# A change to a kernel

A Trainium2 kernel in raw Bass. Each change is traced through the code before it is run; then its result is given, and at the end why.

## The inputs

From the reference program:

~~~python
kernel_name = 'mk_recurrent_d1_jaxref_r8_c19768'
_drawn_inputs = setup_inputs
def setup_inputs(seed: int=0):
    np.random.seed(seed)
    _w = jnp.asarray
    def _L0_attn_setup():
        import jax, jax.numpy as jnp
        import numpy as np
        B, S, E, H = (2, 256, 256, 16)
        NOPE, ROPE, VD = (128, 64, 128)
        QH = NOPE + ROPE
        LORA = 64
        ROPE_THETA = 10000.0
        EPS = 1e-06
        def _rope(xp, cos, sin):
            d2 = xp.shape[-1] // 2
            x1, x2 = (xp[..., :d2], xp[..., d2:])
            return jnp.concatenate([x1 * cos - x2 * sin, x2 * cos + x1 * sin], axis=-1)
        key = jax.random.key(seed)
        ks = jax.random.split(key, 5)
        sd = lambda n: 1.0 / np.sqrt(n)
        return {'x': jax.random.normal(ks[0], (B, S, E), jnp.float32), 'wq': jax.random.normal(ks[1], (E, H * QH), jnp.float32) * sd(E), 'wkv_a': jax.random.normal(ks[2], (E, LORA + ROPE), jnp.float32) * sd(E), 'wkv_b': jax.random.normal(ks[3], (LORA, H * (NOPE + VD)), jnp.float32) * sd(LORA), 'wo': jax.random.normal(ks[4], (H * VD, E), jnp.float32) * sd(H * VD), 'kv_norm_scale': jnp.ones((LORA,), jnp.float32)}
    _L0_attn_in = _L0_attn_setup()
    def _L0_ffn_setup():
        import jax, jax.numpy as jnp
        import numpy as np
        HIDDEN = 256
        INTER = 704
        B, S = (2, 256)
        def _ternary(key, shape):
            return jax.random.randint(key, shape, -1, 2).astype(jnp.float32)
        key = jax.random.key(seed)
        ks = jax.random.split(key, 7)
        x = jax.random.normal(ks[0], (B, S, HIDDEN), dtype=jnp.float32)
        gate_w = _ternary(ks[1], (INTER, HIDDEN))
        up_w = _ternary(ks[2], (INTER, HIDDEN))
        down_w = _ternary(ks[3], (HIDDEN, INTER))
        gate_s = jax.random.uniform(ks[4], (INTER,), minval=0.01, maxval=0.1, dtype=jnp.float32)
        up_s = jax.random.uniform(ks[5], (INTER,), minval=0.01, maxval=0.1, dtype=jnp.float32)
        down_s = jax.random.uniform(ks[6], (HIDDEN,), minval=0.01, maxval=0.1, dtype=jnp.float32)
        return {'x': x, 'gate_w': gate_w, 'up_w': up_w, 'down_w': down_w, 'gate_s': gate_s, 'up_s': up_s, 'down_s': down_s}
    _L0_ffn_in = _L0_ffn_setup()
    _d = {'L0_attn_x': _L0_attn_in['x'], 'L0_attn_wq': _L0_attn_in['wq'], 'L0_attn_wkv_a': _L0_attn_in['wkv_a'], 'L0_attn_wkv_b': _L0_attn_in['wkv_b'], 'L0_attn_wo': _L0_attn_in['wo'], 'L0_attn_kv_norm_scale': _L0_attn_in['kv_norm_scale'], 'L0_ffn_gate_w': _L0_ffn_in['gate_w'], 'L0_ffn_up_w': _L0_ffn_in['up_w'], 'L0_ffn_down_w': _L0_ffn_in['down_w'], 'L0_ffn_gate_s': _L0_ffn_in['gate_s'], 'L0_ffn_up_s': _L0_ffn_in['up_s'], 'L0_ffn_down_s': _L0_ffn_in['down_s']}
    _x0 = _d['L0_attn_x']
    _d['L0_attn_x'] = jax.random.normal(jax.random.fold_in(jax.random.key(seed), 1), (1, 2048, 256), dtype=_x0.dtype)
    del _x0
    return _d
def setup_inputs(seed=0):
    import zlib
    import numpy as np
    out = dict(_drawn_inputs(seed))
    spreads = {'L0_attn_kv_norm_scale': (1.0, 0.6)}
    factors = {'L0_ffn_up_s': 2.809}
    for name, (base, spread) in spreads.items():
        noise = np.random.default_rng([zlib.crc32(name.encode()), seed]).standard_normal(out[name].shape)
        drawn = base * np.exp(spread * noise) if base else spread * noise
        out[name] = jnp.asarray(drawn.astype(out[name].dtype))
    for name, factor in factors.items():
        out[name] = (out[name] * factor).astype(out[name].dtype)
    return out
~~~

## The kernel

This version passes the check below. Parts that the changes do not touch are left out, as marked.

~~~python
from contextlib import ExitStack
import concourse.bass as bass
import concourse.mybir as mybir
F32 = mybir.dt.float32
F32R = mybir.dt.float32r
F16 = mybir.dt.float16
BF16 = mybir.dt.bfloat16
ALU = mybir.AluOpType
ACT = mybir.ActivationFunctionType
AX = mybir.AxisListType
P = 128
S, E = 2048, 256
H, NOPE, ROPE, VD, LORA = 16, 128, 64, 128, 64
INTER = 704
EPS_LN, EPS_RMS = 1e-5, 1e-6
SCALE = float((NOPE + ROPE) ** -0.5)
MASKED = -3.0e38
NT = S // P
KE = E // P
BANK = 512
BLK = BANK // P
NG = NT // BLK
PAIRS = H // 2
QW = 2 * (NOPE + ROPE)
KVW = 2 * (NOPE + VD)
IT = -(-INTER // P)
SBANKS = 5
VW = 2 * LORA + 1
HALF = NT // 2
LAG = 2
PU = 2 * HALF
NU = PAIRS * PU
# ... lines 33 to 45 stand in the diff
def banks(u, m):
    n1 = -(-width(u, 1) // BANK)
    return (range(0, 2), range(2, 2 + n1), range(2 + n1, SBANKS))[m]
SPLIT, BY_ACT, BY_DVE = "split", "act", "dve"
# ... lines 50 to 61 left out
    def after(self, kind, name):
        return self.counts[self.at[name]][kind]
class Steps:
    def __init__(self, names):
        self.names = names
        self.index = {n: i + 1 for i, n in enumerate(names)}
# ... lines 68 to 106 stand in the diff
        else:
            jobs += [(name, pair + 1) for name in JOBS_NEXT.get(k, ())]
# ... lines 109 to 122 left out
def after(kind, name):
    return slots_of(name).after(kind, name)
GROUP_ORDER = (3, 0, 2, 1)
def rope(g):
    return [f"rope{g}.{i}" for i in range(3)]
def side(h, g):
    return [f"{h}{g}hi", f"{h}{g}lo"]
# ... lines 130 to 163 stand in the diff
def group_no(g, pair):
    return NG * pair + GROUP_ORDER.index(g)
def scores_through(u, m=2):
    return 3 * u + m + 1
# ... lines 168 to 174 stand in the diff
        def sem(name):
            return ctx.enter_context(nc.semaphore(name))
        def sb(name, shape, dt=F32, where=ctx):
            return where.enter_context(nc.sbuf_tensor(name, shape, dt))
        xT_hi = sb("xT_hi", [P, KE, S], F32R)
        xT_lo = sb("xT_lo", [P, KE, S], F32R)
        acc = sb("acc", [P, NT, E])
        ident = sb("ident", [P, P])
# ... lines 183 to 205 stand in the diff
        wkva_sb = ub("wkva_sb", [P, KE, P])
# ... lines 207 to 213 stand in the diff
        sq = ub("sq", [P, BLK, LORA])
        krope_c = ub("krope_c", [P, NT, ROPE])
        krope_s = ub("krope_s", [P, NT, ROPE])
        krot = ub("krot", [P, NT, ROPE])
# ... lines 218 to 221 left out
        rstd = ub("rstd", [P, NT])
# ... lines 223 to 227 left out
        prob12 = ab("prob12", [P, 2, W12])
        hl0 = ab("hl0", [P, 2, 2 * W0], F16)
# ... lines 230 to 244 stand in the diff
        mask = ab("mask", [P, P], BF16)
        identb = ab("identb", [P, P], BF16)
# ... lines 247 to 253 left out
        up_raw = fb("up_raw", [P, 2, IT, E])
        down_raw = fb("down_raw", [P, KE, IT * P])
        up_scale = fb("up_scale", [P, 2, IT])
# ... lines 257 to 268 left out
        ffn.close()
        s_ps = ctx.enter_context(nc.psum_tensor("s_ps", [P, SBANKS, BANK], F32))
# ... lines 271 to 277 stand in the diff
        pool_done = sem("pool_done")
        dve_setup = sem("dve_setup")
# ... lines 280 to 286 stand in the diff
        turned0, turned12 = [[sem(f"turned{m}_even"), sem(f"turned{m}_odd")] for m in ("0", "12")]
        pv_done, recip_done, norm_done = sem("pv_done"), sem("recip_done"), sem("norm_done")
        ffn_loaded = sem("ffn_loaded")
# ... lines 290 to 295 left out
        def f32(ap):
            return ap.bitcast(F32)
# ... lines 298 to 300 left out
        def slot_bank(name):
            if name in SETUP.at:
                return setup_bank(SETUP.at[name])
            return slot_ps[:, MAIN.at[name] % 2, :]
# ... lines 305 to 322 left out
        def _(sp):
# ... lines 324 to 333 left out
            def load_ffn():
# ... lines 335 to 340 left out
                for w, src in enumerate((gate_s, up_s)):
                    with nc.allow_non_contiguous_dma(reason="scales, one value to a partition"):
                        sp.dma_start(up_scale[:, w, 0:whole], src[0:whole * P].rearrange("(t p) -> p t", p=P)).then_inc(ffn_loaded, 16)
                        sp.dma_start(up_scale[0:rest, w, whole:whole + 1], src[whole * P:INTER].rearrange("(p o) -> p o", o=1)).then_inc(ffn_loaded, 16)
# ... lines 345 to 364 stand in the diff
            def turn_first(u):
                sp.wait_ge(pool_done, POOL.after(("low", u)))
# ... lines 367 to 369 left out
            def turn_rest(u):
                sp.wait_ge(lo_dve, 2 * u + 2)
                if u >= 2:
                    sp.wait_ge(pv_done, scores_through(u - 2, 2))
# ... lines 374 to 401 stand in the diff
            yv = out[0].rearrange("(t p) d -> p t d", p=P)
            for u in range(2 * NG):
                sp.wait_ge(y_done, u + 1)
# ... lines 405 to 408 left out
        def _(pe_eng):
# ... lines 410 to 421 left out
            def exact(out_ap, parts):
                n = 3 * len(parts)
                i = 0
                for a_hi, a_lo, b_hi, b_lo in parts:
                    for a, b in ((a_hi, b_hi), (a_hi, b_lo), (a_lo, b_hi)):
                        last = nc.tensor.matmul(out_ap, a, b, start=(i == 0), stop=(i == n - 1))
                        i += 1
                return last
            def x_tile(t):
                return [(xT_hi[:, k, t * P:(t + 1) * P], xT_lo[:, k, t * P:(t + 1) * P]) for k in range(KE)]
            def prep_job(name, pair):
# ... lines 433 to 439 left out
                elif name == "wkvT":
                    pe_eng.wait_ge(pool_done, POOL.after(("wkvs", pair)))
                    for i in range(4):
                        last = nc.tensor.transpose(ps[:, i * P:(i + 1) * P], wkvs[:, i * P:(i + 1) * P], ident[:])
# ... lines 444 to 464 stand in the diff
                if name == "wvo":
                    pe_eng.wait_ge(wo_loaded, 16 * (pair + 1))
                    for h in range(2):
                        last = nc.tensor.matmul(ps[:, 0:E], wvT[:, pair % 2, h, :], wo_sb[:, h, :], start=(h == 0), stop=(h == 1))
                    last.then_inc(slot_ready, 1)
# ... lines 470 to 478 stand in the diff
                    for i, j in enumerate((2 * half + 1, 2 * half)):
                        c = slice(j * P, (j + 1) * P)
                        last = exact(ps[:, i * E:(i + 1) * E], [(oT_hi[:, c], oT_lo[:, c], wvo_hi[:], wvo_lo[:])])
# ... lines 482 to 496 left out
            def job(name):
                if name in FFN_PREP:
                    ffn_job(name)
                elif name[0].startswith("out") or name[0] == "wvo":
                    out_job(*name)
# ... lines 502 to 526 stand in the diff
                mm.then_inc(scores_ready, 1)
            def weigh(u, m):
                pe_eng.wait_ge(turned_sem(u, m), turned_count(u))
# ... lines 530 to 541 left out
            def setup_job(name):
# ... lines 543 to 549 left out
                elif name[0] == "kv":
                    pe_eng.wait_ge(wkva_done, 2)
                    pe_eng.wait_ge(dve_freed, after("dve", ("xT", n, KE - 1)))
# ... lines 553 to 563 stand in the diff
                nc.tensor.transpose(o_ps[:, 0:P], ident[:], ident[:])
            for name in SETUP_ORDER:
# ... lines 566 to 619 left out
        def _(act):
            def copy(dst, src):
                return nc.scalar.activation(dst, src, ACT.Copy)
            def slot_of(name):
                act.wait_ge(slot_ready, after("ready", name))
                return slot_bank(name)
            def prep_job(name, pair):
# ... lines 627 to 629 left out
                elif name == "wkvT":
                    blocks = ps.rearrange("p (h v c) -> p h v c", h=2, v=2)
                    copy(wkT[:], blocks[:, :, 0, 0:LORA])
# ... lines 633 to 653 stand in the diff
                elif name.startswith("outT"):
                    copy(oT_hi[:], slot_of((name, pair))).then_inc(hi_done, 1)
            def ffn_job(name):
# ... lines 657 to 663 stand in the diff
                    copy(upT_hi[:, w, k, half * c:(half + 1) * c], ps[:, 0:c]).then_inc(hi_done, 1)
# ... lines 665 to 691 left out
            for name in SETUP_ORDER:
                if name[0] == "xT":
                    _, n, k = name
                    copy(xT_hi[:, k, n * BANK:(n + 1) * BANK], slot_of(name)).then_inc(hi_done, 1)
                elif name[0] == "kv":
# ... lines 697 to 704 stand in the diff
                if u < NU:
# ... lines 706 to 742 left out
        def _(dve):
            steps = [0]
            def then_wait(instruction):
                steps[0] += 1
                instruction.then_inc(dve_setup, 1)
                dve.wait_ge(dve_setup, steps[0])
            def lo_of(name, dst, hi, cols=slice(0, BANK)):
# ... lines 750 to 762 stand in the diff
                    return
# ... lines 764 to 781 left out
            def job(name):
                if name in FFN_PREP:
                    ffn_job(name)
                elif name[0].startswith("out") or name[0] == "wvo":
# ... lines 786 to 793 stand in the diff
                dve.wait_ge(scores_ready, scores_through(u, m))
# ... lines 795 to 801 left out
            def prob_low(u, m):
                w = width(u, m)
                both = halves_of(u, m)
                dve.wait_ge(prob_hi, scores_through(u, m))
# ... lines 806 to 819 stand in the diff
                for t in range(BLK * n, BLK * n + BLK):
                    last = nc.vector.bn_stats(stat[:, t, :], acc[:, t, :])
# ... lines 822 to 842 left out
            def values_and_keys(n):
                tiles = slice(BLK * n, BLK * n + BLK)
                dve.wait_ge(pool_done, POOL.after(f"rms{n}"))
                then_wait(nc.vector.tensor_tensor(kn[:, tiles, :], kraw[:, tiles, 0:LORA],
# ... lines 847 to 864 stand in the diff
            normalise_x(1)
            dve.wait_ge(consts_loaded, 64)
# ... lines 867 to 881 left out
            squares(2)
# ... lines 883 to 897 stand in the diff
                if u >= LAG + 1:
# ... lines 899 to 902 left out
                if u <= NU:
# ... lines 904 to 909 stand in the diff
                    row_max(u + 1, 2)
            def finish(u):
                tiles = slice(2 * u, 2 * u + 2)
# ... lines 913 to 933 left out
        def _(pool):
            def run(name, issue, *waits):
                value = POOL.after(name)
                if value > 1:
                    pool.wait_ge(pool_done, value - 1)
                for s, n in waits:
                    pool.wait_ge(s, n)
                issue().then_inc(pool_done, 1)
            def tt(dst, a, b, op):
                return lambda: nc.gpsimd.tensor_tensor(dst, a, b, op)
            def memset(ap, value):
                return lambda: nc.gpsimd.memset(ap, value)
# ... lines 946 to 956 stand in the diff
            def rope_step(name, pair):
                g, i = int(name[4]), int(name[6])
                n = group_no(g, pair)
# ... lines 960 to 981 stand in the diff
                elif name == "up_scale_zero":
                    run(name, memset(up_scale[:], 0.0))
                elif name == "down_zero":
                    run(name, memset(down_raw[:, :, INTER:IT * P], 0.0))
                elif name == "down_scaled":
# ... lines 987 to 1015 left out
            def key_scale(n):
                c = slice(BLK * n, BLK * n + BLK)
                run(f"rms{n}", tt(rms[:, c], ms_eps[:, c], minus_half[:], ALU.pow), (ms_ready, n + 1))
            def rotate_key(n):
# ... lines 1020 to 1026 stand in the diff
            run("ident", lambda: nc.gpsimd.affine_select(out=ident[:], in_=ident[:], compare_op=ALU.not_equal, fill=1.0,
                                                         base=0, pattern=[[-1, P]], channel_multiplier=1))
# ... lines 1029 to 1043 left out
            rotate_key(1)
            for name in rope(3):
# ... lines 1046 to 1055 stand in the diff
                    step(name)
            for j in range(NG * IT):
# ... lines 1058 to 1083 left out
        args.append(nc.dram_tensor(name, (P, S), F32, kind="ExternalInput").ap())
# ... lines 1085 to 1088 left out
~~~

## The check

Each version is built for the chip and then run in the instruction-level simulator with its race detector on. The run must end, and the outputs must be finite and agree with the reference within bounds. A version can fail by a data race, a semaphore race, a deadlock, NaN or inf, wrong values, a read of memory that it has not written, or a refusal by the build. The simulator fills memory that was never written with NaN and refuses most reads of bytes that still belong to an earlier tile.

## Change 1, to the kernel above

~~~diff
--- before.py
+++ after.py
@@ -33,13 +33,15 @@
 W0 = HALF * P
 W12 = (HALF + 1) * P
 TILE_ORDER = [t for k in range(HALF) for t in (NT - 1 - k, k)]
+def step_of(u):
+    return u % PU // 2
 def tile_of(u, m):
-    k = u % HALF
+    k = step_of(u)
     return k if m == 2 else NT - 1 - k
 def head_of(u):
-    return u // HALF % 2
+    return u % 2
 def width(u, m):
-    k = u % HALF
+    k = step_of(u)
     return (W0, (HALF - k) * P, (k + 1) * P)[m]
 def first_key(m):
     return W0 if m == 1 else 0
@@ -68,39 +70,32 @@
     def after(self, name):
         return self.index[name]
 SETUP_ORDER = [("xT", 0, 0), ("xT", 0, 1), ("xT", 1, 0), ("xT", 1, 1), ("kv", 0), ("wqT", 0), ("xT", 2, 0), ("xT", 2, 1), ("kv", 1),
-               ("wkvT", 0), ("xT", 3, 0), ("xT", 3, 1), ("pe3", 0), ("kv", 2), ("wabs", 0), ("kv", 3), ("K", 0, "B"), ("K", 0, "A"),
-               ("pe0", 0), ("lat3", 0), ("K", 1, "B"), ("K", 1, "A"), ("lat0", 0), ("K", 2, "B"), ("K", 2, "A"),
-               ("K", 3, "B"), ("K", 3, "A")]
+               ("wkvT", 0), ("xT", 3, 0), ("xT", 3, 1), ("kv", 2), ("wabs", 0), ("kv", 3), ("qA3", 0), ("qB3", 0), ("K", 0), ("K", 1),
+               ("qA0", 0), ("K", 2), ("qB0", 0), ("K", 3)]
 WARM_UP = 44
 SETUP_BANKS = 6
 KIND = {"wqT": BY_ACT, "wkvT": BY_ACT, "wabs": SPLIT, "wvo": SPLIT, "xT": SPLIT, "K": SPLIT, "kv": BY_ACT}
-KIND.update({f"pe{g}": BY_ACT for g in range(NG)})
-KIND.update({f"lat{g}": SPLIT for g in range(NG)})
+KIND.update({f"q{h}{g}": SPLIT for h in "AB" for g in range(NG)})
 KIND.update({f"outT{q}": SPLIT for q in range(NG)})
 KIND.update({f"outP{q}{h}": BY_DVE for q in range(NG) for h in "ab"})
 FFN_UP = [("up", w, k, half) for w in range(2) for k in range(KE) for half in range(2)]
 FFN_DOWN = [("down", i) for i in range(IT // 2)]
 FFN_PREP = FFN_UP + FFN_DOWN
 KIND.update({"up": SPLIT, "down": SPLIT})
-JOBS_BEFORE = {0: ["outP0a", "outP0b"], 1: ["outT1"], 3: ["outP1a", "outP1b"], 4: ["outT2"], 6: ["outP2a", "outP2b"],
-               7: ["outT3"], 9: ["outP3a"], 10: ["outP3b"]}
-JOBS_OWN = {10: ["wvo"], 14: ["outT0"]}
-JOBS_NEXT = {2: ["wqT"], 5: ["pe3"], 7: ["wkvT"], 8: ["pe0"], 9: ["wabs"], 11: ["pe2", "lat3"], 12: ["lat0"], 13: ["pe1"],
-             14: ["lat2"], 15: ["lat1"]}
-JOBS_FIRST = {-1: ["pe2"], 0: ["pe1", "lat2"], 1: ["lat1"]}
-JOBS_OWN_LAST = {10: ["wvo"], 12: ["outT0"], 14: ["outP0a", "outP0b"]}
-FFN_COUNT = {7: 1, 8: 2, 9: 1, 11: 2, 12: 1, 13: 2, 15: 2}
-OUT_LAST = [(name, PAIRS - 1) for name in ("outT1", "outP1a", "outP1b", "outT2", "outP2a", "outP2b", "outT3", "outP3a", "outP3b")]
+JOBS_BEFORE = {2: ["outT3"], 4: ["outP3a", "outP3b"]}
+JOBS_OWN = {0: ["qA2"], 1: ["qB2"], 2: ["qA1"], 3: ["qB1"], 5: ["wvo"], 6: ["outT0"], 7: ["outP0a", "outP0b"], 10: ["outT1"],
+            12: ["outP1a", "outP1b"], 14: ["outT2"], 15: ["outP2a", "outP2b"]}
+JOBS_NEXT = {3: ["wqT"], 5: ["wkvT"], 6: ["wabs"], 8: ["qA3"], 9: ["qB3"], 10: ["qA0"], 11: ["qB0"]}
+FFN_COUNT = {8: 1, 9: 2, 10: 1, 11: 2, 13: 2, 14: 1, 15: 2}
+OUT_LAST = [(name, PAIRS - 1) for name in ("outP2a", "outP2b", "outT3", "outP3a", "outP3b")]
 def jobs_at(u):
     pair, k = divmod(u, PU)
     jobs = []
-    if u in JOBS_FIRST:
-        jobs += [(name, 0) for name in JOBS_FIRST[u]]
     if 0 <= u < NU:
         last = pair == PAIRS - 1
         if pair > 0:
             jobs += [(name, pair - 1) for name in JOBS_BEFORE.get(k, ())]
-        jobs += [(name, pair) for name in (JOBS_OWN_LAST if last else JOBS_OWN).get(k, ())]
+        jobs += [(name, pair) for name in JOBS_OWN.get(k, ()) if (name, pair) not in OUT_LAST]
         if last:
             done = sum(n for i, n in FFN_COUNT.items() if i < k)
             jobs += FFN_PREP[done:done + FFN_COUNT.get(k, 0)]
@@ -130,34 +125,23 @@
 POOL_KEY = [[f"rms{n}"] + [f"kr{n}.{i}" for i in range(6)] for n in range(NG)]
 POOL_W = ["wpe_hi", "wpe_lo", "wkvs"]
 POOL_SETUP = ["half", "ones", "ident0", "ident", "wkvs0", "wvT0", "v1", "identb", "mask0", "mask"] + [
-    f"rstd{n}" for n in range(NG)] + [(w, 0) for w in POOL_W] + POOL_KEY[0] + POOL_KEY[1] + [(r, 0) for r in rope(3)] + POOL_KEY[2] + [
-    (r, 0) for r in rope(0)] + POOL_KEY[3]
-POOL_NEXT = {2: ["wpe_hi"], 3: ["wpe_lo"], 4: ["wkvs"], 7: rope(3)[:2], 8: [rope(3)[2], "A3hi"], 9: ["A3lo"], 10: rope(0)[:2],
-             11: [rope(0)[2], "A0hi"], 12: ["A0lo", "B3hi"], 13: ["B3lo", rope(2)[0]], 14: rope(2)[1:], 15: side("A", 2) + ["B0hi"]}
-POOL_OWN = {0: ["B0lo", rope(1)[0]], 1: rope(1)[1:], 2: side("A", 1), 3: side("B", 2), 4: side("B", 1)}
-POOL_FIRST = {0: side("B", 3) + side("B", 0), 1: rope(2), 2: side("A", 2) + rope(1)[:1], 3: rope(1)[1:] + side("A", 1),
-              5: side("B", 2), 6: side("B", 1)}
-POOL_NEXT_FIRST = {4: POOL_W}
-POOL_OWN_LAST = {0: ["B0lo", rope(1)[0]], 1: rope(1)[1:], 2: side("A", 1), 3: side("B", 2), 4: side("B", 1)}
-POOL_FFN = {4: ["up_zero", "up_scale_zero", "down_zero"], 6: ["up_scaled0"], 7: ["up_scaled1"], 8: ["down_scaled"]}
+    f"rstd{n}" for n in range(NG)] + [(w, 0) for w in POOL_W] + POOL_KEY[0] + POOL_KEY[1] + [(r, 0) for r in rope(3)] + POOL_KEY[2] + POOL_KEY[3] + [
+    (r, 0) for r in rope(0)] + [(r, 0) for r in side("B", 3) + side("B", 0)]
+POOL_NEXT = {1: ["wkvs"], 6: ["wpe_hi"], 7: ["wpe_lo"], 10: rope(3)[:1], 11: rope(3)[1:] + ["A3hi"], 12: ["A3lo", rope(0)[0], "B3hi"],
+             13: ["B3lo"] + rope(0)[1:], 14: side("A", 0), 15: side("B", 0)}
+POOL_OWN = {2: rope(2)[:1], 3: rope(2)[1:] + ["A2hi"], 4: ["A2lo", rope(1)[0], "B2hi"], 5: ["B2lo"] + rope(1)[1:], 6: side("A", 1),
+            7: side("B", 1)}
+POOL_FFN = {6: ["up_zero", "up_scale_zero", "down_zero"], 8: ["up_scaled0", "up_scaled1"], 9: ["down_scaled"]}
+ROPE_B_OWN, ROPE_B_NEXT = {4: 2, 6: 1}, {12: 3, 14: 0}
 def steps_at(u):
     pair, k = divmod(u, PU)
     last = pair == PAIRS - 1
-    own = POOL_FIRST if pair == 0 else POOL_OWN_LAST if last else POOL_OWN
-    steps = [(name, pair) for name in own.get(k, ())]
+    steps = [(name, pair) for name in POOL_OWN.get(k, ())]
     if last:
         steps += POOL_FFN.get(k, [])
     else:
-        late = {**{i: n for i, n in POOL_NEXT.items() if i > 4}, **POOL_NEXT_FIRST} if pair == 0 else POOL_NEXT
-        steps += [(name, pair + 1) for name in late.get(k, ())]
+        steps += [(name, pair + 1) for name in POOL_NEXT.get(k, ())]
     return steps
-TABLES_AT = {}
-for u in range(NU):
-    for name in steps_at(u):
-        if not isinstance(name, str) and name[0].startswith("rope") and name[0].endswith(".1"):
-            n = NG * name[1] + GROUP_ORDER.index(int(name[0][4])) + 1
-            if n < NG * PAIRS:
-                TABLES_AT[u + 1] = GROUP_ORDER[n % NG], n // NG
 POOL = Steps(POOL_SETUP + [name for u in range(NU) for name in [("low", u)] + steps_at(u)])
 def query_cols(g):
     return slice(g * BANK, (g + 1) * BANK)
@@ -168,7 +152,7 @@
 def queries_free(head, g, pair):
     if pair == 0:
         return 0
-    return scores_through((pair - 1) * PU + head * HALF + (HALF // 2 if g in (3, 0) else HALF) - 1)
+    return scores_through((pair - 1) * PU + (PU // 2 if g in (3, 0) else PU) - 2 + head)
 def mla_gated_ffn_kernel(nc, x, wq, wkv_a, wkv_b, wo, kv_scale, gate_w, up_w, down_w, gate_s, up_s,
                          down_s, cos_in, sin_in, cosT_in, sinT_in, out):
     with ExitStack() as ctx:
@@ -183,23 +167,29 @@
         attn = ExitStack()
         def ab(name, shape, dt=F32):
             return sb(name, shape, dt, attn)
-        cosT = ab("cosT", [P, BANK])
-        sinT = ab("sinT", [P, BANK])
+        cosT = ab("cosT", [P, S])
+        sinT = ab("sinT", [P, S])
         q_pe = ab("q_pe", [P, BANK])
         q_swap = ab("q_swap", [P, BANK])
         pe = ab("pe", [P, 2, BANK])
+        pe_b = ab("pe_b", [LORA, 2, BANK])
         wq_sb = ab("wq_sb", [P, KE, QW])
-        wpe_hi = ab("wpe_hi", [P, KE, 2, ROPE], F32R)
-        wpe_lo = ab("wpe_lo", [P, KE, 2, ROPE], F32R)
+        wc_hi = ab("wc_hi", [P, KE, 2, P], F32R)
+        wc_lo = ab("wc_lo", [P, KE, 2, P], F32R)
         wqT = ab("wqT", [P, 2, KE, P])
         wkvs = ab("wkvs", [P, KVW])
         wkT = ab("wkT", [P, 2, LORA])
-        QA_hi, QA_lo = ab("QA_hi", [P, S], F32R), ab("QA_lo", [P, S], F32R)
-        KA_hi, KA_lo = ab("KA_hi", [P, S], F32R), ab("KA_lo", [P, S], F32R)
-        KB_hi, KB_lo = ab("KB_hi", [P, S], F32R), ab("KB_lo", [P, S], F32R)
-        QB_hi, QB_lo = ab("QB_hi", [P, S], F32R), ab("QB_lo", [P, S], F32R)
-        Q_hi, Q_lo = [QA_hi, QB_hi], [QA_lo, QB_lo]
-        K_hi, K_lo = [KA_hi, KB_hi], [KA_lo, KB_lo]
+        wvT = ab("wvT", [P, 2, 2, P])
+        wo_sb = ab("wo_sb", [P, 2, E])
+        Q_hi, Q_lo = [[None, None], [None, None]], [[None, None], [None, None]]
+        for part, groups in enumerate(("30", "21")):
+            for head in range(2):
+                Q_hi[head][part] = ab(f"Q{'AB'[head]}{groups}_hi", [P, 2, BANK], F32R)
+                Q_lo[head][part] = ab(f"Q{'AB'[head]}{groups}_lo", [P, 2, BANK], F32R)
+        K_hi, K_lo = ab("K_hi", [P, S], F32R), ab("K_lo", [P, S], F32R)
+        def queries(q, head, g):
+            i = GROUP_ORDER.index(g)
+            return q[head][i // 2][:, i % 2, :]
         setup = ExitStack()
         def ub(name, shape, dt=F32):
             return sb(name, shape, dt, setup)
@@ -207,7 +197,7 @@
         wkva_hi = ub("wkva_hi", [P, KE, P], F32R)
         wkva_lo = ub("wkva_lo", [P, KE, P], F32R)
         kraw = ub("kraw", [P, NT, P])
-        kcat = ub("kcat", [P, NT, 3 * LORA])
+        kcat = ub("kcat", [P, NT, 2 * LORA])
         kn = ub("kn", [P, NT, LORA])
         cos_sb = ub("cos_sb", [P, NT, ROPE // 2])
         sin_sb = ub("sin_sb", [P, NT, ROPE // 2])
@@ -230,15 +220,11 @@
         hl12 = ab("hl12", [P, 2, 2 * W12], F16)
         pT0 = ab("pT0", [P, 2, 2 * HALF, P], F16)
         pT12 = ab("pT12", [P, 2, 2 * (HALF + 1), P], F16)
-        o_pair = ab("o_pair", [P, NT, P])
+        o_tiles = ab("o_tiles", [P, 2, BLK, P])
         oT_hi = ab("oT_hi", [P, BANK], F32R)
         oT_lo = ab("oT_lo", [P, BANK], F32R)
         v = ab("v", [P, NT, VW + 1], F16)
         ones = ab("ones", [P, 1])
-        wvT = ab("wvT", [P, 2, 2, P])
-        wo_sb = ab("wo_sb", [P, 2, E])
-        wabs_hi = ab("wabs_hi", [P, KE, P], F32R)
-        wabs_lo = ab("wabs_lo", [P, KE, P], F32R)
         wvo_hi = ab("wvo_hi", [P, E], F32R)
         wvo_lo = ab("wvo_lo", [P, E], F32R)
         scale_sb = ab("scale_sb", [LORA, 1])
@@ -271,7 +257,8 @@
         slot_ps = ctx.enter_context(nc.psum_tensor("slot_ps", [P, 2, BANK], F32))
         o_ps = ctx.enter_context(nc.psum_tensor("o_ps", [P, BANK], F32))
         x_loaded = [sem(f"x_loaded{n}") for n in range(NG)]
-        consts_loaded, tables_loaded = sem("consts_loaded"), sem("tables_loaded")
+        consts_loaded = sem("consts_loaded")
+        tables_loaded = [sem(f"tables_loaded{g}") for g in range(NG)]
         wq_loaded, wkv_loaded, wo_loaded = sem("wq_loaded"), sem("wkv_loaded"), sem("wo_loaded")
         slot_ready, hi_done = sem("slot_ready"), sem("hi_done")
         act_freed, dve_freed = sem("act_freed"), sem("dve_freed")
@@ -280,7 +267,7 @@
         xn_done, kcat_done, wkva_done = sem("xn_done"), sem("kcat_done"), sem("wkva_done")
         var_ready, ms_ready = sem("var_ready"), sem("ms_ready")
         queries_split = sem("queries_split")
-        swapped = sem("swapped")
+        swapped, rope_b = sem("swapped"), sem("rope_b")
         scores_ready, part_done, max_ready = sem("scores_ready"), sem("part_done"), sem("max_ready")
         exp_done, prob_hi = sem("exp_done"), sem("prob_hi")
         lo_dve = sem("lo_dve")
@@ -345,20 +332,17 @@
                 sp.dma_start(down_raw[:, :, 0:INTER], down_w.rearrange("(k p) i -> p k i", p=P)).then_inc(ffn_loaded, 16)
                 with nc.allow_non_contiguous_dma(reason="scales, one value to a partition"):
                     sp.dma_start(down_scale[:], down_s.rearrange("(k p) -> p k", p=P)).then_inc(ffn_loaded, 16)
-            def load_tables(g, pair):
-                n = group_no(g, pair)
-                if n >= 1:
-                    before = GROUP_ORDER[(n - 1) % NG], (n - 1) // NG
-                    sp.wait_ge(pool_done, POOL.after((f"rope{before[0]}.1", before[1])))
-                sp.dma_start(cosT[:], cosT_in[:, query_cols(g)]).then_inc(tables_loaded, 16)
-                sp.dma_start(sinT[:], sinT_in[:, query_cols(g)]).then_inc(tables_loaded, 16)
+            def load_tables(g):
+                sp.dma_start(cosT[:, query_cols(g)], cosT_in[:, query_cols(g)]).then_inc(tables_loaded[g], 16)
+                sp.dma_start(sinT[:, query_cols(g)], sinT_in[:, query_cols(g)]).then_inc(tables_loaded[g], 16)
             def swap(g, pair):
                 half = ROPE // 2
-                sp.wait_ge(act_freed, after("act", (f"pe{g}", pair)))
+                sp.wait_ge(hi_done, after("hi", (f"qB{g}", pair)))
                 n = group_no(g, pair)
                 if n >= 1:
                     before = GROUP_ORDER[(n - 1) % NG], (n - 1) // NG
                     sp.wait_ge(pool_done, POOL.after((f"rope{before[0]}.2", before[1])))
+                    sp.wait_ge(rope_b, n)
                 for i in range(4):
                     a, b = slice(i * half, (i + 1) * half), slice((i ^ 1) * half, (i ^ 1) * half + half)
                     sp.dma_start(q_swap[a, :], q_pe[b, :]).then_inc(swapped, 16)
@@ -374,28 +358,27 @@
                 sp.dma_start_transpose(pT12[:, u % 2], hl12[:, u % 2, :]).then_inc(turned12[u % 2], 16)
             load(0)
             load_wo(0)
-            load_tables(3, 0)
-            swap(3, 0)
-            load_tables(0, 0)
-            swap(0, 0)
-            load_tables(2, 0)
+            for g in GROUP_ORDER[:2]:
+                load_tables(g)
+            for g in GROUP_ORDER[:2]:
+                swap(g, 0)
+            for g in GROUP_ORDER[2:]:
+                load_tables(g)
             for u in range(NU):
                 pair, k = divmod(u, PU)
                 turn_first(u)
                 for name in jobs_at(u - 1):
-                    if name[0].startswith("pe"):
+                    if name[0].startswith("qB"):
                         swap(int(name[0][2:]), name[1])
-                if u in TABLES_AT:
-                    load_tables(*TABLES_AT[u])
                 turn_rest(u)
                 if pair < PAIRS - 1 and k == 0:
                     sp.wait_ge(slot_ready, after("ready", ("wabs", pair)))
                     sp.wait_ge(pool_done, POOL.after(("wpe_lo", pair)))
                     load(pair + 1)
-                if pair < PAIRS - 1 and k == 11:
+                if pair < PAIRS - 1 and k == 7:
                     sp.wait_ge(slot_ready, after("ready", ("wvo", pair)))
                     load_wo(pair + 1)
-                if pair == PAIRS - 1 and k == 5:
+                if pair == PAIRS - 1 and k == 6:
                     load_ffn()
             sp.wait_ge(pv_done, 3 * NU)
             sp.dma_start(x_in[:], xv).then_inc(x_again, 16)
@@ -444,21 +427,17 @@
                 elif name == "wabs":
                     pe_eng.wait_ge(act_freed, after("act", ("wkvT", pair)))
                     for k in range(KE):
-                        for h in (1, 0):
-                            c = k * P + (1 - h) * LORA
+                        for h in range(2):
+                            c = k * P + h * LORA
                             last = nc.tensor.matmul(ps[:, c:c + LORA], wqT[:, h, k, :], wkT[:, h, :], start=True, stop=True)
-                elif name.startswith("lat"):
+                else:
+                    h, g = "AB".index(name[1]), int(name[2])
                     pe_eng.wait_ge(dve_freed, after("dve", ("wabs", pair)))
-                    c = query_cols(int(name[3:]))
-                    last = exact(ps, [(wabs_hi[:, k, :], wabs_lo[:, k, :], xT_hi[:, k, c], xT_lo[:, k, c]) for k in range(KE)])
-                else:
-                    g = int(name[2:])
                     pe_eng.wait_ge(pool_done, POOL.after(("wpe_lo", pair)))
                     if pair == 0:
                         pe_eng.wait_ge(dve_freed, after("dve", ("xT", g, KE - 1)))
                     c = query_cols(g)
-                    last = exact(ps, [(wpe_hi[:, k, :, :].rearrange("p h c -> p (h c)"), wpe_lo[:, k, :, :].rearrange("p h c -> p (h c)"),
-                                       xT_hi[:, k, c], xT_lo[:, k, c]) for k in range(KE)])
+                    last = exact(ps, [(wc_hi[:, k, h, :], wc_lo[:, k, h, :], xT_hi[:, k, c], xT_lo[:, k, c]) for k in range(KE)])
                 last.then_inc(slot_ready, 1)
             def out_job(name, pair):
                 ps = slot((name, pair))
@@ -470,9 +449,9 @@
                     return
                 q = int(name[4])
                 if name.startswith("outT"):
-                    pe_eng.wait_ge(norm_done, pair * PU + HALF + 2 * q + 2)
+                    pe_eng.wait_ge(norm_done, pair * PU + 4 * q + 4)
                     for j in range(BLK):
-                        last = nc.tensor.transpose(ps[:, j * P:(j + 1) * P], o_pair[:, TILE_ORDER[4 * q + j], :], ident[:])
+                        last = nc.tensor.transpose(ps[:, j * P:(j + 1) * P], o_tiles[:, q % 2, j, :], ident[:])
                 else:
                     pe_eng.wait_ge(dve_freed, after("dve", (f"outT{q}", pair)))
                     half = "ab".index(name[5])
@@ -502,25 +481,25 @@
                 else:
                     prep_job(*name)
             def scores(u, m):
-                pair, k = divmod(u, HALF)
-                pair //= 2
+                pair, k = u // PU, step_of(u)
                 head, t, w, k0 = head_of(u), tile_of(u, m), width(u, m), first_key(m)
                 if u >= 1:
                     pe_eng.wait_ge(exp_done, scores_through(u - 1, max(i for i in range(3) if set(banks(u - 1, i)) & set(banks(u, m)))))
                 if k % (HALF // 2) == 0 and m != 1:
                     g = t // BLK
-                    pe_eng.wait_ge(dve_freed, after("dve", (f"lat{g}", pair)))
+                    pe_eng.wait_ge(dve_freed, after("dve", (f"q{'AB'[head]}{g}", pair)))
                     if pair == 0 and head == 0 and g in GROUP_ORDER[:2]:
                         pe_eng.wait_ge(queries_split, GROUP_ORDER.index(g) + 1)
                     else:
                         pe_eng.wait_ge(pool_done, POOL.after((f"{'AB'[head]}{g}lo", pair)))
-                q = slice(t * P, (t + 1) * P)
+                q = slice(t % BLK * P, (t % BLK + 1) * P)
+                q_hi, q_lo = queries(Q_hi, head, t // BLK), queries(Q_lo, head, t // BLK)
                 for i, b in enumerate(banks(u, m)):
                     c0 = i * BANK
                     c = min(BANK, w - c0)
                     ends = c0 + c == w and m > 0
-                    for j, (a, kk) in enumerate(((Q_hi, K_hi), (Q_hi, K_lo), (Q_lo, K_hi))):
-                        mm = nc.tensor.matmul(s_ps[:, b, 0:c], a[head][:, q], kk[head][:, k0 + c0:k0 + c0 + c],
+                    for j, (a, kk) in enumerate(((q_hi, K_hi), (q_hi, K_lo), (q_lo, K_hi))):
+                        mm = nc.tensor.matmul(s_ps[:, b, 0:c], a[:, q], kk[:, k0 + c0:k0 + c0 + c],
                                               start=(j == 0), stop=(j == 2 and not ends))
                     if ends:
                         mm = nc.tensor.matmul(s_ps[:, b, c - P:c], identb[:], mask[:], start=False, stop=True)
@@ -553,11 +532,10 @@
                     for j in range(BLK):
                         last = exact(ps[:, j * P:(j + 1) * P], [(*a, wkva_hi[:, k, :], wkva_lo[:, k, :]) for k, a in enumerate(x_tile(BLK * n + j))])
                 else:
-                    c = 0 if name[2] == "B" else LORA
                     pe_eng.wait_ge(kcat_done, n + 1)
                     pe_eng.wait_ge(pool_done, POOL.after(f"kr{n}.5"))
                     for j in range(BLK):
-                        last = nc.tensor.transpose(ps[:, j * P:(j + 1) * P], kcat[:, BLK * n + j, c:c + P], ident[:])
+                        last = nc.tensor.transpose(ps[:, j * P:(j + 1) * P], kcat[:, BLK * n + j, :], ident[:])
                 last.then_inc(slot_ready, 1)
             pe_eng.wait_ge(pool_done, POOL.after("ident"))
             for _ in range(WARM_UP):
@@ -633,21 +611,18 @@
                     copy(wvT[:, pair % 2, 0, 0:LORA], blocks[:, 0, 1, 0:LORA])
                     copy(wvT[:, pair % 2, 1, LORA:P], blocks[:, 1, 1, 0:LORA]).then_inc(act_freed, 1)
                 elif name == "wabs":
-                    copy(wabs_hi[:].rearrange("p k c -> p (k c)"), ps[:, 0:KE * P]).then_inc(hi_done, 1)
-                elif name.startswith("lat"):
-                    g = int(name[3:])
-                    c = query_cols(g)
-                    if pair > 0:
-                        act.wait_ge(scores_ready, queries_free(1, g, pair))
-                    copy(QA_hi[LORA:P, c], ps[LORA:P, :])
-                    copy(QB_hi[0:LORA, c], ps[0:LORA, :]).then_inc(hi_done, 1)
-                else:
-                    n = group_no(int(name[2:]), pair)
+                    copy(wc_hi[:, :, :, ROPE:P], ps[:, 0:KE * P].rearrange("p (k h c) -> p k h c", k=KE, h=2)).then_inc(hi_done, 1)
+                else:
+                    h, g = "AB".index(name[1]), int(name[2])
+                    n = group_no(g, pair)
                     if n >= 1:
                         before = GROUP_ORDER[(n - 1) % NG], (n - 1) // NG
                         act.wait_ge(swapped, 64 * n)
                         act.wait_ge(pool_done, POOL.after((f"rope{before[0]}.0", before[1])))
-                    copy(q_pe[:], ps).then_inc(act_freed, 1)
+                    copy(q_pe[h * ROPE:(h + 1) * ROPE, :], ps[0:ROPE, :])
+                    if pair > 0:
+                        act.wait_ge(scores_ready, queries_free(h, g, pair))
+                    copy(queries(Q_hi, h, g)[ROPE:P, :], ps[ROPE:P, :]).then_inc(hi_done, 1)
             def out_job(name, pair):
                 if name == "wvo":
                     copy(wvo_hi[:], slot_of((name, pair))[:, 0:E]).then_inc(hi_done, 1)
@@ -657,7 +632,7 @@
                 ps = slot_of(name)
                 if name == FFN_UP[0]:
                     act.wait_ge(pool_done, POOL.after(("B1lo", PAIRS - 1)))
-                    act.wait_ge(scores_ready, scores_through((PAIRS - 1) * PU + HALF - 1))
+                    act.wait_ge(scores_ready, scores_through((PAIRS - 1) * PU + PU // 2 - 1))
                 if name in FFN_UP:
                     _, w, k, half = name
                     c = IT // 2 * P
@@ -697,8 +672,8 @@
                     n = name[1]
                     copy(kraw[:, BLK * n:BLK * n + BLK, :].rearrange("p t c -> p (t c)"), slot_of(name)).then_inc(act_freed, 1)
                 elif name[0] == "K":
-                    _, n, which = name
-                    copy(K_hi["AB".index(which)][:, n * BANK:(n + 1) * BANK], slot_of(name)).then_inc(hi_done, 1)
+                    _, n = name
+                    copy(K_hi[:, n * BANK:(n + 1) * BANK], slot_of(name)).then_inc(hi_done, 1)
                 else:
                     prep_job(*name)
             for u in range(NU + 1):
@@ -750,13 +725,21 @@
                 dve.wait_ge(hi_done, after("hi", name))
                 nc.vector.tensor_tensor(dst, slot_bank(name)[:, cols], hi, ALU.subtract).then_inc(dve_freed, 1)
             def wabs_lo_of(name):
-                lo_of(name, wabs_lo[:].rearrange("p k c -> p (k c)"), f32(wabs_hi[:].rearrange("p k c -> p (k c)")), slice(0, KE * P))
-            def lat_lo(name):
-                c = query_cols(int(name[0][3:]))
-                ps = slot_bank(name)
                 dve.wait_ge(hi_done, after("hi", name))
-                nc.vector.tensor_tensor(QA_lo[LORA:P, c], ps[LORA:P, :], f32(QA_hi[LORA:P, c]), ALU.subtract)
-                nc.vector.tensor_tensor(QB_lo[0:LORA, c], ps[0:LORA, :], f32(QB_hi[0:LORA, c]), ALU.subtract).then_inc(dve_freed, 1)
+                nc.vector.tensor_tensor(wc_lo[:, :, :, ROPE:P], slot_bank(name)[:, 0:KE * P].rearrange("p (k h c) -> p k h c", k=KE, h=2),
+                                        f32(wc_hi[:, :, :, ROPE:P]), ALU.subtract).then_inc(dve_freed, 1)
+            def query_lo(name):
+                h, g = "AB".index(name[0][1]), int(name[0][2])
+                dve.wait_ge(hi_done, after("hi", name))
+                nc.vector.tensor_tensor(queries(Q_lo, h, g)[ROPE:P, :], slot_bank(name)[ROPE:P, :], f32(queries(Q_hi, h, g)[ROPE:P, :]),
+                                        ALU.subtract).then_inc(dve_freed, 1)
+            def rope_of_b(g, pair):
+                n = group_no(g, pair)
+                dve.wait_ge(pool_done, POOL.after((f"rope{g}.1", pair)))
+                if n >= 2:
+                    before = GROUP_ORDER[(n - 2) % NG], (n - 2) // NG
+                    dve.wait_ge(pool_done, POOL.after((f"B{before[0]}lo", before[1])))
+                nc.vector.tensor_tensor(pe_b[:, n % 2, :], pe[ROPE:P, n % 2, :], q_swap[ROPE:P, :], ALU.add).then_inc(rope_b, 1)
             def out_job(name, pair):
                 if name == "wvo":
                     lo_of((name, pair), wvo_lo[:], f32(wvo_hi[:]), slice(0, E))
@@ -786,8 +769,8 @@
                     out_job(*name)
                 elif name[0] == "wabs":
                     wabs_lo_of(name)
-                elif name[0].startswith("lat"):
-                    lat_lo(name)
+                elif name[0].startswith("q"):
+                    query_lo(name)
             def row_max(u, m):
                 src = score_bank(u, m)
                 r = (2 * u + m // 2) % 4
@@ -806,14 +789,15 @@
                 nc.vector.tensor_tensor(both[:, w:2 * w], prob_of(u, m), both[:, 0:w], ALU.subtract).then_inc(lo_dve, 1)
             def normalise(u):
                 pair, k = divmod(u, PU)
-                head, high, low = head_of(u), tile_of(u, 0), tile_of(u, 2)
+                head = head_of(u)
                 o = o_ps[:, 0:2 * (LORA + 1)].rearrange("p (t c) -> p t c", t=2)
                 dve.wait_ge(pv_done, scores_through(u))
                 nc.vector.reciprocal(rinv[:, u % 2, :], o[:, :, LORA]).then_inc(recip_done, 1)
                 dve.wait_ge(recip_done, u + 1)
-                if pair > 0 and k < HALF and k % 2 == 0:
-                    dve.wait_ge(slot_ready, after("ready", (f"outT{k // 2}", pair - 1)))
-                nc.vector.tensor_tensor(o_pair[:, high:(low - 1 if low else None):low - high, head * LORA:(head + 1) * LORA],
+                q, j = divmod(k // 2, 2)
+                if k % 4 == 0 and (q >= 2 or pair > 0):
+                    dve.wait_ge(slot_ready, after("ready", (f"outT{(q - 2) % NG}", pair - (q < 2))))
+                nc.vector.tensor_tensor(o_tiles[:, q % 2, 2 * j:2 * j + 2, head * LORA:(head + 1) * LORA],
                                         o[:, :, 0:LORA], rinv[:, u % 2, :].unsqueeze(2).to_broadcast([P, 2, LORA]), ALU.mult).then_inc(norm_done, 1)
             def stats(n):
                 dve.wait_ge(x_loaded[n], 16)
@@ -847,18 +831,16 @@
                                                   rms[:, tiles].unsqueeze(2).to_broadcast([P, BLK, LORA]), ALU.mult))
                 then_wait(nc.vector.tensor_copy(v[:, tiles, 0:LORA], kn[:, tiles, :]))
                 nc.vector.tensor_tensor(v[:, tiles, LORA + 1:VW], kn[:, tiles, :], v[:, tiles, 0:LORA], ALU.subtract)
-                nc.vector.tensor_scalar(kcat[:, tiles, 0:LORA], kn[:, tiles, :], SCALE, None, ALU.mult)
-                nc.vector.tensor_scalar(kcat[:, tiles, 2 * LORA:3 * LORA], kn[:, tiles, :], SCALE, None, ALU.mult).then_inc(kcat_done, 1)
+                nc.vector.tensor_scalar(kcat[:, tiles, ROPE:P], kn[:, tiles, :], SCALE, None, ALU.mult).then_inc(kcat_done, 1)
             def keys_lo(n):
                 c = slice(n * BANK, (n + 1) * BANK)
-                for i, which in ((1, "B"), (0, "A")):
-                    lo_of(("K", n, which), K_lo[i][:, c], f32(K_hi[i][:, c]))
+                lo_of(("K", n), K_lo[:, c], f32(K_hi[:, c]))
             def split_first(g):
-                c = query_cols(g)
-                src = pe[0:LORA, group_no(g, 0) % 2, :]
+                src = pe[0:ROPE, group_no(g, 0) % 2, :]
+                hi, lo = queries(Q_hi, 0, g)[0:ROPE, :], queries(Q_lo, 0, g)[0:ROPE, :]
                 dve.wait_ge(pool_done, POOL.after((f"rope{g}.2", 0)))
-                then_wait(nc.vector.tensor_copy(QA_hi[0:LORA, c], src))
-                nc.vector.tensor_tensor(QA_lo[0:LORA, c], src, f32(QA_hi[0:LORA, c]), ALU.subtract).then_inc(queries_split, 1)
+                then_wait(nc.vector.tensor_copy(hi, src))
+                nc.vector.tensor_tensor(lo, src, f32(hi), ALU.subtract).then_inc(queries_split, 1)
             stats(0)
             stats(1)
             normalise_x(0)
@@ -883,15 +865,19 @@
             wabs_lo_of(("wabs", 0))
             squares(3)
             nc.vector.memset(acc[:, 0:NT // 2, :], 0.0)
+            query_lo(("qA3", 0))
+            query_lo(("qB3", 0))
             keys_lo(0)
             values_and_keys(2)
+            rope_of_b(3, 0)
+            split_first(3)
             nc.vector.memset(acc[:, NT // 2:NT, :], 0.0)
-            lat_lo(("lat3", 0))
             keys_lo(1)
             values_and_keys(3)
-            lat_lo(("lat0", 0))
-            split_first(3)
+            query_lo(("qA0", 0))
             keys_lo(2)
+            query_lo(("qB0", 0))
+            rope_of_b(0, 0)
             split_first(0)
             keys_lo(3)
             for u in range(-1, NU + LAG + 1):
@@ -904,6 +890,11 @@
                     for name in jobs_at(u - 1):
                         job(name)
                 if 0 <= u < NU:
+                    pair, k = divmod(u, PU)
+                    if k in ROPE_B_OWN:
+                        rope_of_b(ROPE_B_OWN[k], pair)
+                    if k in ROPE_B_NEXT and pair < PAIRS - 1:
+                        rope_of_b(ROPE_B_NEXT[k], pair + 1)
                     prob_low(u, 1)
                     prob_low(u, 2)
                 if u + 1 < NU:
@@ -946,11 +937,11 @@
             def weight_step(name, pair):
                 pew = wq_sb[:].rearrange("p k (h c) -> p k h c", h=2)[:, :, :, NOPE:NOPE + ROPE]
                 if name == "wpe_hi":
-                    free = ((slot_ready, after("ready", ("pe1", pair - 1))),) if pair > 0 else ()
-                    run((name, pair), tt(wpe_hi[:], pew, ones[:].unsqueeze(2).unsqueeze(3).to_broadcast([P, KE, 2, ROPE]), ALU.mult),
+                    free = ((slot_ready, after("ready", ("qB1", pair - 1))),) if pair > 0 else ()
+                    run((name, pair), tt(wc_hi[:, :, :, 0:ROPE], pew, ones[:].unsqueeze(2).unsqueeze(3).to_broadcast([P, KE, 2, ROPE]), ALU.mult),
                         (wq_loaded, 16 * (pair + 1)), *free)
                 elif name == "wpe_lo":
-                    run((name, pair), tt(wpe_lo[:], pew, wpe_hi[:].bitcast(F32), ALU.subtract))
+                    run((name, pair), tt(wc_lo[:, :, :, 0:ROPE], pew, wc_hi[:, :, :, 0:ROPE].bitcast(F32), ALU.subtract))
                 else:
                     run((name, pair), tt(wkvs[0:LORA, :], wkvs[0:LORA, :], scale_sb[:].to_broadcast([LORA, KVW]), ALU.mult),
                         (wkv_loaded, 16 * (pair + 1)), (consts_loaded, 64))
@@ -960,22 +951,23 @@
                 turned = pe[:, n % 2, :]
                 if i == 0:
                     done = ((queries_split, n - 1),) if 2 <= n < 4 else ()
-                    run((name, pair), tt(turned, q_pe[:], cosT[:], ALU.mult), (act_freed, after("act", (f"pe{g}", pair))),
-                        (tables_loaded, 32 * (n + 1)), *done)
+                    run((name, pair), tt(turned, q_pe[:], cosT[:, query_cols(g)], ALU.mult), (hi_done, after("hi", (f"qB{g}", pair))),
+                        (tables_loaded[g], 32), *done)
                 elif i == 1:
-                    run((name, pair), tt(q_swap[:], q_swap[:], sinT[:], ALU.mult), (swapped, 64 * (n + 1)))
-                else:
-                    run((name, pair), tt(turned, turned, q_swap[:], ALU.add))
+                    run((name, pair), tt(q_swap[:], q_swap[:], sinT[:, query_cols(g)], ALU.mult), (swapped, 64 * (n + 1)))
+                else:
+                    run((name, pair), tt(turned[0:ROPE, :], turned[0:ROPE, :], q_swap[0:ROPE, :], ALU.add))
             def split_step(name, pair):
                 head, g = "AB".index(name[0]), int(name[1])
-                rows = slice(head * LORA, (head + 1) * LORA)
-                c = query_cols(g)
-                src = pe[rows, group_no(g, pair) % 2, :]
+                n = group_no(g, pair)
+                src = (pe_b if head else pe)[0:ROPE, n % 2, :]
+                hi, lo = queries(Q_hi, head, g)[0:ROPE, :], queries(Q_lo, head, g)[0:ROPE, :]
                 if name.endswith("hi"):
                     free = ((scores_ready, queries_free(head, g, pair)),) if pair > 0 else ()
-                    run((name, pair), tt(Q_hi[head][rows, c], src, ones[rows, :].to_broadcast([LORA, BANK]), ALU.mult), *free)
-                else:
-                    run((name, pair), tt(Q_lo[head][rows, c], src, Q_hi[head][rows, c].bitcast(F32), ALU.subtract))
+                    added = ((rope_b, n + 1),) if head else ()
+                    run((name, pair), tt(hi, src, ones[0:ROPE, :].to_broadcast([ROPE, BANK]), ALU.mult), *free, *added)
+                else:
+                    run((name, pair), tt(lo, src, hi.bitcast(F32), ALU.subtract))
             def ffn_step(name):
                 if name == "up_zero":
                     run(name, memset(up_raw[:, :, IT - 1, :], 0.0))
@@ -1020,7 +1012,7 @@
                 c = slice(BLK * n, BLK * n + BLK)
                 rotate(lambda i: f"kr{n}.{i}", kraw[:, c, LORA:P], krot[:, c, :], krope_c[:, c, :], krope_s[:, c, :], n,
                        (act_freed, after("act", ("kv", n))), (consts_loaded, 64))
-                run(f"kr{n}.5", lambda: nc.gpsimd.tensor_scalar(kcat[:, c, LORA:2 * LORA], krot[:, c, :], SCALE, 1.0, ALU.mult, ALU.mult))
+                run(f"kr{n}.5", lambda: nc.gpsimd.tensor_scalar(kcat[:, c, 0:ROPE], krot[:, c, :], SCALE, 1.0, ALU.mult, ALU.mult))
             run("half", memset(minus_half[:], -0.5))
             run("ones", memset(ones[:], 1.0))
             run("ident0", memset(ident[:], 0.0))
@@ -1046,10 +1038,13 @@
                 rope_step(name, 0)
             key_scale(2)
             rotate_key(2)
+            key_scale(3)
+            rotate_key(3)
             for name in rope(0):
                 rope_step(name, 0)
-            key_scale(3)
-            rotate_key(3)
+            for g in GROUP_ORDER[:2]:
+                for name in side("B", g):
+                    split_step(name, 0)
             for u in range(NU):
                 prob_low(u)
                 for name in steps_at(u):
~~~

### Trace

1. Hunks in order.
 - `step_of`, `head_of`, `width`: the heads now alternate per unit u, and k = u%16//2.
 - Job tables: `pe`/`lat` jobs become `qA`/`qB` per group; `K` becomes one job per block.
 - Pool tables: `POOL_FFN` moves from k=4,6,7,8 to k=6,8,9, with `side("B", 1)` at k=7; new `ROPE_B_OWN`/`ROPE_B_NEXT`.
 - `queries_free`: new formula.
 - SBUF: `cosT`/`sinT` grow to [P,S]; new `pe_b`; `wpe_*`+`wabs_*` become `wc_*`; `wvT`/`wo_sb` move ahead of the setup region; Q is split by groups; one K pair; `kcat` has 128 columns; `o_tiles` replaces `o_pair`.
 - Semaphores: four `tables_loaded`, new `rope_b`.
 - SP: tables load once; `swap` waits on `hi_done` and `rope_b`; `load_wo` at k=7, `load_ffn` at k=6.
 - PE, ACT, DVE, Pool bodies follow the new layout.

2. Index arithmetic. For u=0: head 0, k=0, tiles 15 and 0, widths 1024, 1024, 128. u=1 gives the same tiles for head 1. u=15: k=7, tiles 8 and 7, widths 1024, 128, 1024. `banks` still gives 2+2+1 or 2+1+2, five in all. Groups 3 and 0 serve k=0..3 (u=0..7), groups 2 and 1 serve u=8..15. `queries_free` for head 0, g=3: 8-2+0 = 6; head 1: 7; g=2: 14 and 15. Those are each head's last uses. Closed.

3. Query job operands. `wc` columns 0:64 are rope, 64:128 absorbed, so psum rows 0:64 carry rope and 64:128 the latent. `kcat` matches: 0:ROPE from `kr{n}.5`, ROPE:P from `values_and_keys`. ACT copies `ps[0:ROPE]` into `q_pe[64:128]` for head B; source and destination start at quadrant boundaries, in different quadrants, with one tensor input. On DVE, `pe[ROPE:P]` and `q_swap[ROPE:P]` both start at partition 64, so the two SBUF inputs share a quadrant, which the Trainium skill's VectorE page asks for to avoid the hang. Pool operands in `split_step` are all SBUF rows 0:64. Legal.

4. Setup order as a deadlock question. PE: qA3, qB3, K0, K1, qA0, K2, qB0, K3. DVE frees in the order qA3, qB3, K0, K1, qA0, K2, qB0, K3: equal. `rope_of_b(3,0)` waits `rope3.1`, which waits `swapped` 64 from `swap(3,0)`, which waits hi of qB3: already produced. `swap(0,0)` waits `rope3.2` and `rope_b` 1. Pool's B3 steps come last in setup and need `rope_b` 1; B0 needs 2. `qB0` on ACT waits `swapped` 64 and `rope3.0`. No cycle in these lines.

5. `o_tiles` reuse. q = k//4, j = k//2%2; u=0,1 fill pair slots 0,1 for both heads; u=2,3 slots 2,3. `outT{q}` waits `norm_done` at pair*16+4q+4, and buffer q%2 is reused at k%4==0 after `outT` of q-2 has been read; for k=0 of a later pair that is outT2 of pair-1, for k=4 outT3 of pair-1. That job is at k=2 (JOBS_BEFORE), ahead of normalise for k=4. Column order is TILE_ORDER[4q+j], high then low. Closed.

6. `pe` and `q_swap` lifetimes inside attention. `swap` of n waits `rope_b` n, so q_swap's upper half is not overwritten before DVE read it. `pe[:, n%2]` upper half is overwritten at `rope.0` of n+2, and Pool has already passed `B` of n (waits `rope_b` n+1): rope2.0 at k=2 follows B3 at k=13 of the previous pair, rope1.0 at k=4 follows B0 at k=15. `pe_b[n%2]` is guarded by `B..lo` of n-2. All close by those waits.

7. The FFN buffers reuse attention's memory: does any early FFN write meet a late attention reader? ACT's wait before the first `upT_hi` on `B1lo` and on the last score of the "30" queries shows that overlap. New attention layout in bytes per partition from its base: cosT 0–8192, sinT –16384, q_pe –18432, q_swap 18432–20480, pe –24576, pe_b –28672. FFN from its base: `up_raw` 2*6*256*4 = 12288, `down_raw` 2*768*4 = 6144 to 18432, `up_scale` 18432–18480. The lines just before `up_raw` are left out; if the bases coincide and `up_raw` is first, `up_scale` lies on q_swap's first 48 bytes, in all 128 partitions.

8. Last pair, who still uses q_swap? Pool: `rope1.0` at k=4, `rope1.1` and `rope1.2` at k=5. DVE: `ROPE_B_OWN` 6:1, so `rope_of_b(1, 7)` at k=6 reads `q_swap[ROPE:P, :]`. Pool at k=6 runs low(u), A1hi, A1lo, then `up_zero`, `up_scale_zero`, `down_zero`. `run("up_scale_zero", memset(up_scale[:], 0.0))` carries only `pool_done` value-1. The one Pool wait on that `rope_b` increment is in `B1hi` at k=7, after the memset. In the old order B1hi and B1lo stood at k=4 ahead of `up_zero`, and the add that reads q_swap was Pool's own.

9. Could another chain order it? A1hi waits only `queries_free` of pair 6. Pool's low(u) body is left out; its input, the probability part of u, needs a row maximum of u, which DVE finishes in iteration u-1, while `rope_of_b` runs inside iteration u. DVE waits for `rope1.1` before the read, which bounds the read from below only. `load_ffn` at SP's k=6 is later still. No printed line places the memset after the DVE read.

10. Other writes of that set. `up_zero` covers cosT/sinT bytes, last read by Pool's own `rope1.1`. `down_zero` touches 18176–18432, the tail of q_pe, last read by `rope1.0` and by the swap DMA, whose `swapped` 256-style count `rope1.1` awaited. Those close. `upT_hi` waits on `B1lo`, which implies `rope_b`. If hidden tensors precede `up_raw`, these writes shift further into q_swap, pe and pe_b, still before B1.

11. Space: attention changes by +12288 +4096 +2048 -2048 -16384 -4096 = -4096; the setup stage by about +2048. The limit total cannot be formed from the printed lines.

12. Weighing: the attention-internal handoffs close by `rope_b`, and the FFN overlay at k=6 of the last pair has an unordered Pool write against a DVE read of q_swap. Values may even come out right, but nothing orders the pair, so the race detector is forecast to report it. The remaining doubt is the hidden base of the FFN stack.

Verdict before the run: it fails with a data race (chance of passing: 23 in 100).

### Result

The version failed with a data race.

~~~text
RaceCondition: Single-core race (core 0)
WRITE(up_scale) without proper synchronization with prior op READ(q_swap) which is DVE instruction #1243, but this WRITE is only synchronized with DVE instructions through #1231.
Prior Instruction I-18734 : DVE TensorTensor wait:S[pool_done]>=384 out=[dt.float32@pe_b_set+512:[[1024, 64], [1, 512]]] in=[dt.float32@pe_set+66048:[[1024, 64], [1, 512]], dt.float32@q_swap_set+32768:[[512, 64], [1, 512]]] op=AluOpType.add  update:S[rope_b]++1
Current Instruction I-20211 :  PL Memset wait:S[pool_done]>=404 out=[dt.float32@up_scale_set:[[12, 128], [1, 12]]] mode=Const constant=0  update:S[pool_done]++1
~~~

## Trying a fix

Step 8 found it: `rope_of_b(1, 7)` is DVE #1243, reading `q_swap`; the Pool memset of `up_scale`, behind `pool_done` 404, is ordered only through DVE #1231. The repair must put the 32nd `rope_b` increment before the zeroing; gating `up_zero` also covers the memsets after it.

~~~diff
--- before.py
+++ after.py
@@ -971,5 +971,5 @@
             def ffn_step(name):
                 if name == "up_zero":
-                    run(name, memset(up_raw[:, :, IT - 1, :], 0.0))
+                    run(name, memset(up_raw[:, :, IT - 1, :], 0.0), (rope_b, NG * PAIRS))
                 elif name == "up_scale_zero":
                     run(name, memset(up_scale[:], 0.0))
~~~

Group 1 of pair 7 has n = 31, so its add brings `rope_b` to 32, which is also the total. Every FFN memset then follows the read. The add needs only `rope1.1` from k=5, and `B1hi` already waits for 32 one unit later, so a deadlock is unlikely. The main risk is a later overlay race that the first report hid, since the load waits and some FFN buffers are left out. Chance of passing: 82 in 100.

The patched version passed the check.

The run confirms the cure: ordering `up_zero` after the last `rope_b` increment clears the report, and no race or deadlock hidden behind it appeared; the patched version was not run on a chip. The wait gives up the overlap of `up_zero`, whose bytes lie in `cosT` and `sinT`, with the DVE read; `up_scale_zero` was the narrower place. The add also has a wait for `B0lo`, but Pool completes that step before `rope1.1`, so this second wait demands nothing further of Pool.

## Why change 1 failed

The deciding rule, from the Trainium skill's architecture page, is that engines run independently, and unsynchronised access by two of them to the same memory is a real hazard. Before the change, Pool itself read `q_swap` in `tt(turned, turned, q_swap[:], ALU.add)`, ahead of `up_zero`, and the `pool_done` wait in `run` ordered the two. A chip could get zeros in up to twelve `q_swap` columns; not run there.

The trace in hindsight. Steps 7 and 8 decided it. Step 7 rested on left-out lines for the FFN base; the message settles that `up_scale` overlaps q_swap, and its access pattern shows 12 words per partition.

Step 10 is false in two details. "`swapped` 256-style count": the wait is 64*(31+1) = 2048. "`down_zero` touches 18176–18432" leaves out 15104–15360, in sinT's group 3 columns (1728–1792), last read by Pool's `rope3.1`; its conclusion still holds. Its "shift further into q_swap, pe and pe_b" was a guess. Step 8 wrongly lists `rope1.0` among the users of q_swap: it reads `q_pe` and `cosT` only.

To carry over. When a step that reads a buffer moves from one engine to another, recheck every later write to that buffer and to memory overlaid on it: an order that the old engine's own chain of steps gave (here the `pool_done` wait in `run`) must now come from a wait that follows the new reader, such as one on its semaphore.
